# A change to a kernel

A Trainium2 kernel in raw Bass. Each change is traced through the code before it is run; then its result is given, and at the end why.

## The inputs

From the reference program:

~~~python
kernel_name = 'mk_decoder_preln_d2_seqx_r8_d6f03a'
~~~

The reference program's inputs, by name, type and shape:

~~~text
x: float32 [32, 56, 128]
ctx_1024: float32 [32, 1500, 128]
L0_attn_Wq: float32 [128, 128]
L0_attn_Wk: float32 [128, 128]
L0_attn_Wv: float32 [128, 128]
L0_attn_rel_table: float32 [255, 16]
L0_attn_gamma: float32 [128]
L0_attn_beta: float32 [128]
L0_xattn_Wq: float32 [128, 1024]
L0_xattn_bq: float32 [1024]
L0_xattn_Wk: float32 [128, 1024]
L0_xattn_bk: float32 [1024]
L0_xattn_Wv: float32 [128, 1024]
L0_xattn_bv: float32 [1024]
L0_xattn_Wo: float32 [1024, 128]
L0_xattn_bo: float32 [128]
L0_ffn_Wg: float32 [128, 8]
L0_ffn_W1: float32 [8, 128, 512]
L0_ffn_b1: float32 [8, 512]
L0_ffn_W2: float32 [8, 512, 128]
L0_ffn_b2: float32 [8, 128]
L1_attn_k1: float32 [16, 128]
L1_attn_k2: float32 [16, 128]
L1_attn_k3: float32 [16, 128]
L1_attn_a1: float32 [16, 64, 1]
L1_attn_a2: float32 [16, 64, 1]
L1_attn_b1: float32 [16, 64, 1]
L1_attn_b2: float32 [16, 64, 1]
L1_attn_c: float32 [16, 64, 1]
L1_attn_value_weight: float32 [16, 128, 64]
L1_attn_output_weight: float32 [16, 128, 64]
L1_xattn_Wq: float32 [128, 128]
L1_xattn_Wk: float32 [128, 128]
L1_xattn_Wv: float32 [128, 128]
L1_xattn_Wo: float32 [128, 128]
L1_ffn_shared_gate: float32 [256, 128]
L1_ffn_shared_up: float32 [256, 128]
L1_ffn_shared_down: float32 [128, 256]
L1_ffn_gate_w: float32 [8, 128, 256]
L1_ffn_up_w: float32 [8, 128, 256]
L1_ffn_down_w: float32 [8, 256, 128]
L1_ffn_router_w: float32 [8, 128]
L1_ffn_routing_bias: float32 [8]
~~~

## The kernel

This version passes the check below. Parts that the changes do not touch are left out, as marked.

~~~python
import numpy as np
import concourse.bass as bass
from contextlib import ExitStack
from concourse import mybir
ALU = mybir.AluOpType
ACT = mybir.ActivationFunctionType
F32 = mybir.dt.float32
BF16 = mybir.dt.bfloat16
F16 = mybir.dt.float16
AX = mybir.AxisListType.X
B, S, D, H = 32, 56, 128, 16
NT = 16
TP = NT * 128
SK = 1500
KT, NK = 125, 12
ARENA_WORDS = 44900
TWO_PI = 2 * np.pi
class Waits:
    def __init__(self, e):
        self.e, self.had = e, {}
    def wait_ge(self, sem, n):
        if self.had.get(id(sem), 0) < n:
            self.had[id(sem)] = n
            self.e.wait_ge(sem, n)
class Signal:
    def __init__(self, sem, base, step):
        self.sem, self.base, self.step = sem, base, step
    def __call__(self, n):
        return self.sem, self.base + self.step * n
class Stage:
    def __init__(self, **parts):
        self.parts = parts
    def run(self, engine, e, w):
        if engine in self.parts:
            self.parts[engine](e, w)
def decoder(nc, a, out):
    with ExitStack() as ctx:
        def sb(name, shape, dt=F32):
            return ctx.enter_context(nc.sbuf_tensor(name, shape, dt))
        sems = {}
        def signal(name, total, step=1):
            if name not in sems:
                sems[name] = [ctx.enter_context(nc.semaphore(name)), 0]
            s = Signal(sems[name][0], sems[name][1], step)
            sems[name][1] += total * step
            return s
        ps = ctx.enter_context(nc.psum_tensor("ps", [128, 8, 512], F32))
        XR = sb("XR", [128, NT, D])
        ident = sb("ident", [128, 128])
        XT = [sb("XT0", [128, TP]), sb("XT1", [128, TP])]
        ARENA = sb("ARENA", [128, ARENA_WORDS])
        st = sb("st", [128, NT, 6])
        mv = sb("mv", [128, NT, 2])
        rs = sb("rs", [128, NT])
        xn = sb("xn", [128, 4, D])
        mhalf = sb("mhalf", [128, 1])
        place = {}
        def mem(n, dt=F32):
            w = n if dt == F32 else (n + 1) // 2
            place["used"] += w
            assert place["used"] <= ARENA_WORDS, place["used"]
# ... lines 62 to 68 stand in the diff
        def ln_stats(e, w, k, t):
            n = 16 * k + t
# ... lines 71 to 82 stand in the diff
            if n >= 4:
                w.wait_ge(*ln_t(n - 3))
            e.tensor_scalar(xn[:, n % 4, :], XR[:, t, :], mv[:, t, 0:1], rs[:, t:t + 1],
                            ALU.subtract, ALU.mult).then_inc(ln_x.sem, 1)
        def ln_turn(e, w, k, t, bk, free):
            n = 16 * k + t
            w.wait_ge(*id_in(1))
            if free[bk]:
                w.wait_ge(*free[bk])
            w.wait_ge(*ln_x(n + 1))
            e.transpose(ps[:, bk, 0:128], xn[:, n % 4, :], ident[:, :]).then_inc(ln_t.sem, 1)
            free[bk] = ln_out(n + 1)
        def ln_copy(e, w, k, t, bk):
            n = 16 * k + t
            w.wait_ge(*ln_t(n + 1))
            e.copy(XT[k % 2][:, 128 * t:128 * t + 128], ps[:, bk, 0:128]).then_inc(ln_out.sem, 1)
        def final_dve(e, w, k, t):
            ln_stats(e, w, k, t)
            if t:
                ln_scale(e, w, k, t - 1)
            if t == NT - 1:
                ln_scale(e, w, k, t)
        def final_pe(e, w, k, t, free, banks=(7, 7)):
            if t:
                ln_turn(e, w, k, t - 1, banks[(t - 1) % 2], free)
            if t == NT - 1:
                ln_turn(e, w, k, t, banks[t % 2], free)
        def final_act(e, w, k, t, banks=(7, 7)):
            if t:
                ln_copy(e, w, k, t - 1, banks[(t - 1) % 2])
            if t == NT - 1:
                ln_copy(e, w, k, t, banks[t % 2])
        free = [None] * 8
        def first_sp(e, w):
            xv = a["x"].rearrange("(t h) s d -> h s t d", h=2)
            for n in range(4):
                sl = slice(4 * n, 4 * n + 4)
                w.wait_ge(*xr_zero(n + 1))
                for h in range(2):
                    e.dma_start(XR[64 * h:64 * h + S, sl, :], xv[h][:, sl]).then_inc(x_in[n].sem, 16)
                if n == 0:
                    e.dma_start(ident[:, :], a["c_ident"]).then_inc(id_in.sem, 16)
        def first_pool(e, w):
            for n in range(4):
                e.memset(XR[:, 4 * n:4 * n + 4, :], 0.0).then_inc(xr_zero.sem, 1)
            e.memset(mhalf[:, :], -0.5).then_inc(half_set.sem, 1)
        def l0_attn():
            wq, wk, wv = mem(128), mem(128), mem(128)
            gam, bet, hm, pm = mem(128), mem(128), mem(8), mem(128)
            qT, kT = mem(TP), mem(TP)
            Km = mem(2 * 2 * 448).rearrange("p (i b h k) -> p i b h k", i=2, b=2, h=8)
            Vb = mem(B * 144).rearrange("p (b c n) -> p b c n", b=B, c=8)
            relb = mem(8 * 112).rearrange("p (e f k) -> p e f k", e=8, f=2)
            bT = mem(8 * 64).rearrange("p (h n) -> p h n", h=8)
            base = mem(NT * 128).rearrange("p (t c n) -> p t c n", t=NT, c=8)
            E = mem(3 * 896).rearrange("p (i h k) -> p i h k", i=3, h=H)
            PT = mem(2 * 8 * 128).rearrange("p (i h n) -> p i h n", i=2, h=8)
            xd = mem(2 * 448).rearrange("p (i b f s) -> p i b f s", i=2, b=4, f=2)
            mx = mem(3 * 16)
            rc = mem(2 * 16).rearrange("p (i c j) -> p i c j", i=2, c=8)
            o = mem(2 * 128).rearrange("p (i n) -> p i n", i=2)
            y = mem(2 * 128).rearrange("p (i n) -> p i n", i=2)
            xT = XT[0]
            rel_parts = [(ap, f, max(16 * ap, 56 * f), min(16 * ap + 16, 56 * f + 56))
                         for ap in range(7) for f in range(2)]
            rel_parts = [r for r in rel_parts if r[2] < r[3]]
            w_in, gb_in, head_in, par_in = (signal(n, c, 16) for n, c in
                                            (("w_in", 3), ("gb_in", 2), ("head_in", 1), ("par_in", 1)))
            rel_in = signal("rel_in", len(rel_parts), 16)
            bias_zero, rel_t, bias_cp = signal("bias_zero", 1), signal("rel_t", 2), signal("bias_cp", 2)
            q_mm, k_mm, q_cp, k_cp = (signal(n, 4) for n in ("q_mm", "k_mm", "q_cp", "k_cp"))
            doubled, v_mm, v_cp = signal("doubled", 8), signal("v_mm", 8), signal("v_cp", 8)
            v_one, base_mm, base_cp = signal("v_one", 1), signal("base_mm", 4), signal("base_cp", 4)
            heads_p, scored = signal("heads_p", 16), signal("scored", 16)
# ... lines 157 to 163 stand in the diff
                for key in ([("P", t - 1, 0), ("P", t - 1, 1)] if 1 <= t < NT + 1 else []) + \
                        ([("ln", t - 5)] if t >= 5 else []):
                    ring += 1
                    at[key] = 4 + ring % 3 if t < NT + 2 else 1
            def load(e, w):
                for n, dst in (("Wq", wq), ("Wk", wk), ("Wv", wv)):
                    e.dma_start(dst, a["L0_attn_" + n]).then_inc(w_in.sem, 16)
                for n, dst in (("gamma", gam), ("beta", bet)):
                    e.dma_start(dst, a["L0_attn_" + n].rearrange("(o d) -> o d", o=1).broadcast_to([128, 128])) \
                        .then_inc(gb_in.sem, 16)
                e.dma_start(hm, a["c_head"]).then_inc(head_in.sem, 16)
                e.dma_start(pm, a["c_parity"]).then_inc(par_in.sem, 16)
                rt = a["L0_attn_rel_table"]
                for ap, f, lo, hi in rel_parts:
                    src = bass.AP(rt.tensor, (6 - ap) * 16 + 56 * (lo - 16 * ap), [[56, hi - lo], [112, 8], [1, 56]])
                    e.dma_start(relb[lo - 56 * f:hi - 56 * f, :, f, :], src).then_inc(rel_in.sem, 16)
            def prep_pool(e, w):
                e.memset(bT[0:112, :, :], 0.0).then_inc(bias_zero.sem, 1)
            def pe(e, w):
                def scores(t):
                    b0 = 2 * (t % 2)
                    w.wait_ge(*q_cp(t // 4 + 1))
                    w.wait_ge(*free[b0])
                    w.wait_ge(*free[b0 + 1])
                    w.wait_ge(*heads_p(t + 1))
                    for r in range(2):
                        rows = slice(64 * r, 64 * r + 64)
                        for b in range(2):
                            c = 64 * (2 * t + b)
                            m = e.matmul(ps[64 * b:64 * b + 64, b0 + r, 0:448], qT[rows, c:c + 64],
                                         Km[rows, t % 2, b].rearrange("p h k -> p (h k)"), start=True, stop=True)
                    m.then_inc(scored.sem, 1)
                    free[b0] = free[b0 + 1] = shifted(t + 1)
                def project(n):
                    w.wait_ge(*w_in(3))
                    w.wait_ge(*ln_out(4 * n + 4))
                    sl = slice(512 * n, 512 * n + 512)
                    for bk, wt, mm, cp in ((2, wq, q_mm, q_cp), (3, wk, k_mm, k_cp)):
                        if free[bk]:
                            w.wait_ge(*free[bk])
                        e.matmul(ps[:, bk, :], wt, xT[:, sl], start=True, stop=True).then_inc(mm.sem, 1)
                        free[bk] = cp(n + 1)
                    for v in (2 * n, 2 * n + 1):
                        bk = 4 + v % 4
                        w.wait_ge(*doubled(v + 1))
                        if free[bk]:
                            w.wait_ge(*free[bk])
                        for i in range(4):
                            m = e.matmul(ps[0:112, bk, 128 * i:128 * i + 128],
                                         xd[:, v % 2, i].rearrange("p f s -> p (f s)"), wv, start=True, stop=True)
                        m.then_inc(v_mm.sem, 1)
                        free[bk] = v_cp(v + 1)
                for n in range(5):
                    if n < 4:
                        for t in range(4 * n, 4 * n + 4):
                            final_pe(e, w, 0, t, free, (0, 1))
                    if n == 4:
                        w.wait_ge(*rel_in(len(rel_parts)))
                        for half in range(2):
                            bk = 2 + half
                            w.wait_ge(*free[bk])
                            for i in range(4):
                                m = e.transpose(ps[0:112, bk, 56 * i:56 * i + 56],
                                                relb[0:56, 4 * half + i].rearrange("p f k -> p (f k)"), ident[0:56, 0:56])
                            m.then_inc(rel_t.sem, 1)
                            free[bk] = bias_cp(half + 1)
                    if n:
                        project(n - 1)
                scores(0)
                for t in range(NT + 5):
                    if t + 1 < NT:
                        scores(t + 1)
                    if t == 1:
                        w.wait_ge(*v_cp(8))
                        w.wait_ge(*bias_cp(2))
                        for g in range(4):
                            w.wait_ge(*free[4 + g])
                            for c in range(2):
                                for b in range(2):
                                    m = e.matmul(ps[64 * b:64 * b + 64, 4 + g, 256 * c:256 * c + 256], bT[0:112, 2 * g + c, :],
                                                 Vb[0:112, b:B:2, 2 * g + c, 0:16], start=True, stop=True)
                            m.then_inc(base_mm.sem, 1)
                            free[4 + g] = base_cp(g + 1)
                    u = t - 1
                    if 0 <= u < NT:
                        w.wait_ge(*exped(u + 1))
                        for q in range(2):
                            bk = at["P", u, q]
                            w.wait_ge(*free[bk])
                            for k in range(4):
                                pr = 4 * q + k
                                m = e.transpose(ps[0:112, bk, 128 * k:128 * k + 128],
                                                E[:, u % 3, 2 * pr:2 * pr + 2, :].rearrange("p h k -> p (h k)"), ident[:, :])
                            m.then_inc(turned.sem, 1)
                            free[bk] = p_cp(2 * u + q + 1)
                    u = t - 2
                    if 0 <= u < NT:
                        w.wait_ge(*v_one(1))
                        w.wait_ge(*free[7])
                        w.wait_ge(*p_cp(2 * u + 2))
                        for pr in range(8):
                            for b in range(2):
                                n = 144 * (u % 2) + 18 * pr
                                m = e.matmul(ps[64 * b:64 * b + 64, 7, n:n + 18], PT[0:112, u % 2, pr, 64 * b:64 * b + 64],
                                             Vb[0:112, 2 * u + b, pr, :], start=True, stop=True)
                        m.then_inc(applied.sem, 1)
                        free[7] = divided(u + 1)
                    if t >= 5:
                        ln_turn(e, w, 1, t - 5, at["ln", t - 5], free)
                    if t == NT + 1:
                        stages[1].parts["front_pe"](e, w)
            def dve(e, w):
                for n in range(6):
                    if n < 4:
                        w.wait_ge(*x_in[n](2))
                        for t in range(4 * n, 4 * n + 4):
                            final_dve(e, w, 0, t)
                    if n == 4:
                        w.wait_ge(*bias_zero(1))
                        for half in range(2):
                            w.wait_ge(*rel_t(half + 1))
                            for i in range(4):
                                m = e.tensor_copy(bT[0:112, 7 - (4 * half + i), 0:56], ps[0:112, 2 + half, 56 * i:56 * i + 56])
                            m.then_inc(bias_cp.sem, 1)
                    if n >= 2:
                        w.wait_ge(*par_in(1))
                        for v in (2 * n - 4, 2 * n - 3):
                            w.wait_ge(*v_mm(v + 1))
                            e.tensor_tensor(Vb[0:112, 4 * v:4 * v + 4, :, 0:16],
                                            ps[0:112, 4 + v % 4, :].rearrange("p (b c n) -> p b c n", b=4, c=8),
                                            pm[0:112].rearrange("p (c n) -> p c n", c=8).unsqueeze(1)
                                            .broadcast_to([112, 4, 8, 16]), ALU.mult).then_inc(v_cp.sem, 1)
                for t in range(NT + 5):
                    v = t - 3
                    if 0 <= v < NT:
                        pv = ps[:, 7, 144 * (v % 2):144 * (v % 2) + 144].rearrange("p (c n) -> p c n", c=8)
                        w.wait_ge(*applied(v + 1))
                        e.reciprocal(rc[:, v % 2], pv[:, :, 16:18]).then_inc(inverted.sem, 1)
                        if v >= 2:
                            w.wait_ge(*post_y(v - 1))
                        w.wait_ge(*inverted(v + 1))
                        e.tensor_tensor(o[:, v % 2, :].rearrange("p (c j d) -> p c j d", c=8, j=2),
                                        pv[:, :, 0:16].rearrange("p c (j d) -> p c j d", j=2),
                                        rc[:, v % 2].unsqueeze(3).broadcast_to([128, 8, 2, 8]), ALU.mult).then_inc(divided.sem, 1)
                        w.wait_ge(*base_cp(4))
                        w.wait_ge(*divided(v + 1))
                        e.tensor_tensor(o[:, v % 2, :], o[:, v % 2, :], base[:, v].rearrange("p c n -> p (c n)"), ALU.add) \
                            .then_inc(based.sem, 1)
                        w.wait_ge(*based(v + 1))
# ... lines 313 to 320 stand in the diff
                        mxi = mx[:, 16 * i:16 * i + 16].rearrange("p (g j) -> p g j", g=2)
                        w.wait_ge(*scored(t + 1))
                        e.tensor_reduce(mxi, sv, AX, ALU.max).then_inc(maxed.sem, 1)
                        if t >= 3:
                            w.wait_ge(*turned(2 * t - 4))
                        w.wait_ge(*maxed(t + 1))
                        e.tensor_tensor(E[:, i].rearrange("p (g j) k -> p g j k", g=2), sv,
                                        mxi.unsqueeze(3).broadcast_to([128, 2, 8, 56]),
                                        ALU.subtract).then_inc(shifted.sem, 1)
                    if t == 2:
                        stages[1].parts["prep_dve"](e, w)
                    if 4 <= t < NT + 4:
                        w.wait_ge(*added(t - 3))
                        ln_stats(e, w, 1, t - 4)
                    if 0 <= v < NT:
                        if v >= 2:
                            w.wait_ge(*added(v - 1))
                        w.wait_ge(*post_inv(v + 1))
                        e.tensor_scalar(y[:, v % 2, :], o[:, v % 2, :], mv[:, v, 0:1], rs[:, v:v + 1],
                                        ALU.subtract, ALU.mult).then_inc(post_y.sem, 1)
                    if t >= 5:
                        ln_scale(e, w, 1, t - 5)
                    if t == NT + 2:
                        stages[1].parts["front_dve"](e, w)
            def act(e, w):
                for n in range(5):
                    if n < 4:
                        for t in range(4 * n, 4 * n + 4):
                            final_act(e, w, 0, t, (0, 1))
                    if n:
                        b0 = 2
                        sl = slice(512 * n - 512, 512 * n)
                        w.wait_ge(*q_mm(n))
                        e.copy(qT[:, sl], ps[:, b0, :]).then_inc(q_cp.sem, 1)
                        w.wait_ge(*k_mm(n))
                        e.copy(kT[:, sl], ps[:, b0 + 1, :]).then_inc(k_cp.sem, 1)
                for t in range(NT + 5):
                    if t == 1:
                        for g in range(4):
                            w.wait_ge(*base_mm(g + 1))
                            e.copy(base[:, :, 2 * g:2 * g + 2, :].rearrange("p t c n -> p c t n"),
                                   ps[:, 4 + g, :].rearrange("p (c t n) -> p c t n", c=2, t=NT)).then_inc(base_cp.sem, 1)
                    u = t - 1
                    if 0 <= u < NT:
                        for q in range(2):
                            if u >= 2:
                                w.wait_ge(*applied(u - 1))
                            w.wait_ge(*turned(2 * u + q + 1))
                            e.copy(PT[0:112, u % 2, 4 * q:4 * q + 4, :],
                                   ps[0:112, at["P", u, q], :].rearrange("p (k n) -> p k n", k=4)).then_inc(p_cp.sem, 1)
                    if t < NT:
                        w.wait_ge(*shifted(t + 1))
                        e.activation(E[:, t % 3], E[:, t % 3], ACT.Exp, bias=0.0, scale=1.0).then_inc(exped.sem, 1)
                    if t >= 5:
                        ln_copy(e, w, 1, t - 5, at["ln", t - 5])
                    if t == NT + 2:
                        stages[1].parts["front_act"](e, w)
            def pool(e, w):
                def heads(t):
                    w.wait_ge(*head_in(1))
                    w.wait_ge(*k_cp(t // 4 + 1))
                    if t >= 2:
                        w.wait_ge(*scored(t - 1))
                    k = kT[:, 128 * t:128 * t + 128].rearrange("p (b s) -> p b s", b=2)[:, :, 0:56]
                    e.tensor_tensor(Km[:, t % 2], k.unsqueeze(2).broadcast_to([128, 2, 8, 56]),
                                    hm.unsqueeze(1).unsqueeze(3).broadcast_to([128, 2, 8, 56]), ALU.mult).then_inc(heads_p.sem, 1)
                for n in range(5):
                    if n < 4:
                        for t in range(4 * n, 4 * n + 4):
                            ln_power(e, w, 0, t)
                    if n:
                        for v in (2 * n - 2, 2 * n - 1):
                            w.wait_ge(*ln_out(2 * v + 2))
                            if v >= 2:
                                w.wait_ge(*v_mm(v - 1))
                            e.tensor_copy(xd[:, v % 2], xT[:, 256 * v:256 * v + 256].rearrange("p (b s) -> p b s", b=4)[:, :, 0:56]
                                          .unsqueeze(2).broadcast_to([128, 4, 2, 56])).then_inc(doubled.sem, 1)
                    if n == 3:
                        heads(0)
                w.wait_ge(*par_in(1))
                e.tensor_copy(Vb[0:112, :, :, 16:18].rearrange("p b c n -> p (b c) n"),
                              pm[0:112, 0:16:8].unsqueeze(1).broadcast_to([112, B * 8, 2])).then_inc(v_one.sem, 1)
                heads(1)
                for t in range(NT + 5):
                    v = t - 3
# ... lines 406 to 413 stand in the diff
                        stages[1].parts["prep_pool"](e, w)
                    if 0 <= v < NT:
                        w.wait_ge(*gb_in(2))
                        w.wait_ge(*post_y(v + 1))
                        e.tensor_tensor(y[:, v % 2, :], y[:, v % 2, :], gam, ALU.mult).then_inc(post_g.sem, 1)
                        w.wait_ge(*post_g(v + 1))
                        e.tensor_tensor(y[:, v % 2, :], y[:, v % 2, :], bet, ALU.add).then_inc(post_b.sem, 1)
                        w.wait_ge(*post_b(v + 1))
                        e.tensor_tensor(XR[:, v, :], XR[:, v, :], y[:, v % 2, :], ALU.add).then_inc(added.sem, 1)
            return Stage(load=load, prep_pool=prep_pool, pe=pe, dve=dve, act=act, pool=pool,
                         end=lambda: [ln_t(32), ln_x(32), ln_out(32), ln_inv(32)])
        def l0_xattn():
            wq, wk, wv = mem(1024), mem(1024), mem(1024)
            wo = mem(1024).rearrange("p (c n) -> p c n", c=8)
            bq, bk_, bv = mem(8), mem(8), mem(8)
            bo, one1 = mem(128), mem(128)
            msk = mem(448)
            mskb = mem(448, BF16)
            idb = mem(128, BF16)
            ck = mem(B * 56).rearrange("p (b k) -> p b k", b=B)
            E = mem(3 * 1024).rearrange("p (i c r k) -> p i c r k", i=3, c=8, r=2)
            bvr = mem(1024).rearrange("p (c n) -> p c n", c=8)
            xb = mem(128)
            qT = mem(2 * 1024).rearrange("p (i c n) -> p i c n", i=2, c=8)
            kT = mem(2 * 896).rearrange("p (i c b k) -> p i c b k", i=2, c=8, b=2)
            V = mem(2 * 1024).rearrange("p (i b n) -> p i b n", i=2, b=2)
            PT = mem(8 * 128).rearrange("p (c n) -> p c n", c=8)
            CT = mem(8 * 128).rearrange("p (c n) -> p c n", c=8)
            mx, sm, rc = (mem(3 * 16).rearrange("p (i c r) -> p i c r", i=3, c=8) for _ in range(3))
            xT = XT[1]
            p = "L0_xattn_"
            loads = [(wq, a[p + "Wq"]), (wk, a[p + "Wk"]), (wv, a[p + "Wv"]),
                     (wo, a[p + "Wo"].rearrange("(c p) n -> p c n", p=128)),
                     (bq, a[p + "bq"]), (bk_, a[p + "bk"]), (bv, a[p + "bv"]),
                     (bo[0:1, :], a[p + "bo"].rearrange("(o n) -> o n", o=1)), (msk, a["c_causal"]),
                     (ck, a["ctxT"][:, :, 0:56].rearrange("b p k -> p b k"))]
            T_BANK, Q_BANK, C_BANK, K_BANK, O_BANK, LN_BANK, V_BANK = 2, 4, 6, 2, 4, 5, 6
            xw_in = signal("xw_in", len(loads), 16)
            one_set, pad_zero, consts = signal("one_set", 1), signal("pad_zero", 1), signal("consts", 2)
            bv_wide, xb_mm, xb_cp = signal("bv_wide", 1), signal("xb_mm", 1), signal("xb_cp", 1)
            q_mm, k_mm, q_cp, k_cp = (signal(n, NT) for n in ("q_mm", "k_mm", "q_cp", "k_cp"))
            v_mm, v_cp = signal("v_mm", B), signal("v_cp", B)
            scored, maxed, shifted, exped = (signal(n, 16) for n in ("scored", "maxed", "shifted", "exped"))
            summed, inverted, divided = signal("summed", 16), signal("inverted", 16), signal("divided", 16)
            turned, p_cp = signal("turned", 32), signal("p_cp", 32)
            applied, c_cp = signal("applied", 32), signal("c_cp", 32)
            projected, joined, added = signal("projected", 16), signal("joined", 16), signal("added", 16)
            def load(e, w):
                for dst, src in loads:
                    e.dma_start(dst, src).then_inc(xw_in.sem, 16)
            def prep_pool(e, w):
                e.memset(one1[0:1, :], 1.0).then_inc(one_set.sem, 1)
                e.memset(E, 0.0).then_inc(pad_zero.sem, 1)
            def prep_dve(e, w):
                w.wait_ge(*xw_in(len(loads)))
                e.tensor_scalar(mskb, msk, 8.0, None, ALU.mult).then_inc(consts.sem, 1)
                w.wait_ge(*id_in(1))
                e.tensor_copy(idb, ident[:, :]).then_inc(consts.sem, 1)
                e.tensor_copy(bvr, bv.unsqueeze(2).broadcast_to([128, 8, 128])).then_inc(bv_wide.sem, 1)
            def pe_queries(e, w, t):
                w.wait_ge(*ln_out(16 + t + 1))
                for c in range(8):
                    w.wait_ge(*free[Q_BANK + c // 4])
                    m = e.matmul(ps[:, Q_BANK + c // 4, 128 * (c % 4):128 * (c % 4) + 128], wq[:, 128 * c:128 * c + 128],
                                 xT[:, 128 * t:128 * t + 128], start=True, stop=True)
                m.then_inc(q_mm.sem, 1)
                free[Q_BANK] = free[Q_BANK + 1] = q_cp(t + 1)
            def pe_keys(e, w, t):
                for c in range(8):
                    w.wait_ge(*free[K_BANK + c // 4])
                    m = e.matmul(ps[:, K_BANK + c // 4, 112 * (c % 4):112 * (c % 4) + 112], wk[:, 128 * c:128 * c + 128],
                                 ck[:, 2 * t:2 * t + 2, :], start=True, stop=True)
                m.then_inc(k_mm.sem, 1)
                free[K_BANK] = free[K_BANK + 1] = k_cp(t + 1)
            def pe_values(e, w, t):
                wr = wv.rearrange("p (c r d) -> p r c d", c=8, r=2)
                for b in range(2):
                    w.wait_ge(*free[V_BANK + b])
                    for r in range(2):
                        m = e.matmul(ps[64 * r:64 * r + 56, V_BANK + b, :], ck[:, 2 * t + b, :], wr[:, r],
# ... lines 494 to 572 left out
            def dve_queries(e, w, t):
# ... lines 574 to 576 left out
                e.tensor_tensor(qT[:, t % 2], ps[:, Q_BANK:Q_BANK + 2, :].rearrange("p g (c n) -> p (g c) n", c=4),
                                bq.unsqueeze(2).broadcast_to([128, 8, 128]), ALU.add).then_inc(q_cp.sem, 1)
            def dve_keys(e, w, t):
# ... lines 580 to 582 left out
                e.tensor_tensor(kT[:, t % 2].rearrange("p (g c) b k -> p g c (b k)", g=2),
                                ps[:, K_BANK:K_BANK + 2, 0:448].rearrange("p g (c n) -> p g c n", c=4),
                                bk_.rearrange("p (g c) -> p g c", g=2).unsqueeze(3).broadcast_to([128, 2, 4, 112]),
                                ALU.add).then_inc(k_cp.sem, 1)
# ... lines 587 to 589 left out
            def dve(e, w):
                queries, keys = (lambda t, f=f: f(e, w, t) for f in (dve_queries, dve_keys))
                for t in range(NT + 2):
# ... lines 593 to 606 left out
                    if t < NT:
                        w.wait_ge(*exped(t + 1))
                        e.tensor_reduce(sm[:, i], Ei, AX, ALU.add).then_inc(summed.sem, 1)
# ... lines 610 to 615 left out
                    if 1 <= t <= NT:
                        w.wait_ge(*added(t))
                        w.wait_ge(*projected(t))
                        e.tensor_tensor(XR[:, t - 1, :], ps[:, O_BANK, 0:128], XR[:, t - 1, :], ALU.add).then_inc(joined.sem, 1)
                        w.wait_ge(*joined(t))
                        ln_stats(e, w, 2, t - 1)
# ... lines 622 to 633 left out
            def act(e, w):
                for t in range(NT + 2):
# ... lines 636 to 642 left out
                    if t < NT:
                        w.wait_ge(*shifted(t + 1))
                        e.activation(E[:, t % 3, :, :, 0:56], E[:, t % 3, :, :, 0:56], ACT.Exp, bias=0.0, scale=0.125) \
# ... lines 646 to 657 left out
            def pool(e, w):
                w.wait_ge(*xb_cp(1))
                for t in range(NT):
                    e.tensor_tensor(XR[:, t, :], XR[:, t, :], xb, ALU.add).then_inc(added.sem, 1)
# ... lines 662 to 670 left out
            return Stage(load=load, prep_pool=prep_pool, prep_dve=prep_dve, front_pe=front_pe, front_dve=front_dve,
                         front_act=front_act, pe=pe, dve=dve, act=act, pool=pool,
                         end=lambda: [ln_t(48), ln_x(48), ln_out(48), ln_inv(48)])
# ... lines 674 to 685 left out
        def top1(e, w, L, M, t1, t8, L2, rev, best):
# ... lines 687 to 689 left out
            e.tensor_tensor(L2, t8, L, ALU.add).then_inc(best.sem, 1)
# ... lines 691 to 695 left out
        def experts(xT, order, nchunk, up, down, bias, gate, W, final, due, mid_pe, mid_dve, chores):
# ... lines 697 to 791 left out
            def act(e, w):
                nb = 0
                for k in range(K + 1):
                    if k < K:
                        x = order[k % ne]
                        for c in range(nchunk):
                            if gate:
# ... lines 799 to 801 left out
                                e.activation(sg[:, c % 2, :], ps[:, nb % 4, 0:448], ACT.Silu, bias=0.0, scale=1.0) \
                                    .then_inc(gated.sem, 1)
                                nb += 2
                            else:
# ... lines 806 to 808 left out
                                e.activation(hT[:, k % 2, c, :], ps[:, nb % 4, 0:448], ACT.Gelu, bias=bias(x, c), scale=1.0) \
                                    .then_inc(gated.sem, 1)
                                nb += 1
                    if k >= 1:
# ... lines 813 to 819 left out
                        else:
                            e.activation(Y[:, j % NY, :], ps[:, 4 + j % 2, 0:448], ACT.Identity, bias=bias(order[i], None),
                                         scale=1.0).then_inc(y_cp.sem, 1)
# ... lines 823 to 830 left out
            def dve(e, w):
# ... lines 832 to 846 left out
                def add(j):
                    n, i = divmod(j, ne)
                    if i:
# ... lines 850 to 853 left out
                        e.tensor_tensor(o, o, dense(Y[:, j % NY, :]), ALU.add).then_inc(summed.sem, 1)
                    if n and i == 2:
                        rows(n - 1)
                def rows(n):
                    r = XR[:, 4 * n:4 * n + 4, :]
                    w.wait_ge(*acc_turn(n + 1))
                    e.tensor_tensor(r, ps[:, 6, :].rearrange("p (t n) -> p t n", t=4), r, ALU.add).then_inc(acc_add.sem, 1)
# ... lines 861 to 865 left out
                for k in range(K + 1):
# ... lines 867 to 876 left out
                    while done < min(due(k), K):
                        weigh(done)
                        if done:
                            add(done - 1)
# ... lines 881 to 883 left out
                add(K - 1)
# ... lines 885 to 891 left out
        def l0_ffn():
# ... lines 893 to 961 left out
            def dve(e, w):
# ... lines 963 to 970 left out
                e.tensor_reduce(t2, G, AX, ALU.add).then_inc(gates.sem, 1)
# ... lines 972 to 986 left out
                e.tensor_tensor(K1, K1, K2, ALU.add).then_inc(kept.sem, 1)
                e.tensor_tensor(t8, M1, M2, ALU.add).then_inc(weigh.sem, 1)
# ... lines 989 to 991 left out
                e.tensor_reduce(t3, t8, AX, ALU.add).then_inc(weigh.sem, 1)
                w.wait_ge(*weigh(3))
                e.tensor_scalar(t3, t3, 1e-9, None, ALU.add).then_inc(weigh.sem, 1)
# ... lines 995 to 1002 left out
            def act(e, w):
                w.wait_ge(*gates(2))
                e.activation(G, G, ACT.Exp, bias=0.0, scale=1.0).then_inc(gate_exp.sem, 1)
# ... lines 1006 to 1008 left out
            return Stage(load=load, prep_pool=prep_pool, prep_dve=prep_dve, pe=pe, dve=dve, act=act, pool=pool, sp=x_sp,
                         end=lambda: [ln_t(64), ln_x(64), ln_out(64), ln_inv(64)])
        def l1_attn():
# ... lines 1012 to 1051 left out
            def chore_dve(e, w, i):
# ... lines 1053 to 1056 left out
                if part == 0:
                    w.wait_ge(*a1_in(len(loads)))
                    w.wait_ge(*a2_in(3 + 2 * r))
                    e.scalar_tensor_tensor(ar, A_, nv, ar, ALU.mult, ALU.add).then_inc(angle.sem, 1)
                    w.wait_ge(*angle(5 * r + 1))
                    e.tensor_scalar(ai, ar, 1.0 / TWO_PI, 12582912.0, ALU.mult, ALU.add).then_inc(angle.sem, 1)
                    w.wait_ge(*angle(5 * r + 2))
                    e.tensor_scalar(ai, ai, 12582912.0, None, ALU.subtract).then_inc(angle.sem, 1)
                elif part == 1:
                    w.wait_ge(*angle(5 * r + 3))
                    e.scalar_tensor_tensor(ar, ai, -6.28125, ar, ALU.mult, ALU.add).then_inc(angle.sem, 1)
                    w.wait_ge(*angle(5 * r + 4))
                    e.scalar_tensor_tensor(ar, ai, -(TWO_PI - 6.28125), ar, ALU.mult, ALU.add).then_inc(angle.sem, 1)
                    w.wait_ge(*angle(5 * r + 5))
                    e.tensor_scalar(ar, ar, 3.1415925, -3.1415925, ALU.min, ALU.max).then_inc(p2_clip.sem, 1)
                else:
# ... lines 1073 to 1075 left out
                    e.tensor_reduce(Pk, h16(ar), AX, ALU.add).then_inc(total.sem, 1)
            def chore_act(e, w, i):
                r, part = divmod(i, 3)
                if r < 2 and part == 1:
                    w.wait_ge(*p2_clip(r + 1))
                    e.activation(ar, ar, ACT.Sin, bias=0.0, scale=1.0).then_inc(sine.sem, 1)
# ... lines 1082 to 1145 left out
            def dve(e, w):
# ... lines 1147 to 1151 left out
                e.tensor_tensor(zg[:, :, :, 0:16], zs[:, :, :, 0:16], P1.unsqueeze(1).unsqueeze(1).broadcast_to([128, 2, 8, 16]),
                                ALU.add).then_inc(z_step.sem, 1)
# ... lines 1154 to 1156 left out
                for t in range(NT + 4):
# ... lines 1158 to 1165 left out
                    if t == 0:
# ... lines 1167 to 1174 left out
                        e.tensor_tensor(den, den, diag, ALU.add).then_inc(d_step.sem, 1)
# ... lines 1176 to 1181 left out
                    if 0 <= u < NT:
# ... lines 1183 to 1190 left out
                        e.tensor_tensor(O[:, u % 2], O[:, u % 2], O2, ALU.add).then_inc(o_add.sem, 1)
                    u = t - 3
                    if 0 <= u < NT:
                        w.wait_ge(*projected(u + 1))
                        e.tensor_tensor(XR[:, u, :], ps[:, X_BANK, 0:128], XR[:, u, :], ALU.add).then_inc(joined.sem, 1)
                        w.wait_ge(*joined(u + 1))
                        ln_stats(e, w, 4, u)
                    stages[4].parts["early_dve"](e, w, t)
            def act(e, w):
                w.wait_ge(*p2_clip(3))
                e.activation(P2, P2, ACT.Exp, bias=0.0, scale=1.0).then_inc(p2_exp.sem, 1)
                w.wait_ge(*z_step(3))
                e.activation(z, z, ACT.Exp, bias=0.0, scale=1.0).then_inc(z_exp.sem, 1)
# ... lines 1204 to 1222 left out
            def pool(e, w):
                between = stages[4].parts["between"]
                for t in range(NT + 3):
# ... lines 1226 to 1233 left out
                    if t >= 3:
                        ln_power(e, w, 4, t - 3)
                        between.append(ln_inv(64 + t - 3 + 1))
# ... lines 1237 to 1241 left out
            return Stage(load=load, load_rest=load_rest, chore_dve=chore_dve, chore_act=chore_act, sp=sp, pe=pe, dve=dve, act=act, pool=pool,
                         end=lambda: [ln_t(80), ln_x(80), ln_out(80), ln_inv(80)])
        def l1_xattn():
# ... lines 1245 to 1294 left out
            k_cp, k_cos, k_sum, k_hi, k_lo = (signal("k_" + n, 3 * B) for n in ("cp", "cos", "sum", "hi", "lo"))
# ... lines 1296 to 1438 left out
            def sp_step(e, w, step):
                kind, b = step[:2]
                if kind == "query" and b in (0, 3):
# ... lines 1442 to 1444 left out
                    for k, src in enumerate((Qh, Ql)):
# ... lines 1446 to 1601 left out
            def dve_step(e, w, step):
                kind, b = step[:2]
                b1 = at.get(step)
                if kind == "query":
# ... lines 1606 to 1615 left out
                    e.tensor_tensor(Q[:, sl], Q[:, sl], Qt, ALU.add).then_inc(q_step.sem, 1)
# ... lines 1617 to 1650 left out
                elif kind == "full":
# ... lines 1652 to 1655 left out
                    e.tensor_tensor(Q1[:, b % 2, :], ps[:, b1, 0:448], Q0[:, b % 3].rearrange("p g j s -> p (g j s)"),
                                    ALU.add).then_inc(q_full.sem, 1)
# ... lines 1658 to 1669 left out
                elif kind == "out":
                    t = step[1]
                    w.wait_ge(*projected(t + 1))
                    e.tensor_tensor(XR[:, t, :], ps[:, b1, 0:128], XR[:, t, :], ALU.add).then_inc(joined.sem, 1)
# ... lines 1674 to 1684 left out
            def act_step(e, w, step):
# ... lines 1686 to 1708 left out
                elif kind == "score":
# ... lines 1710 to 1713 left out
                    for h in range(2):
                        w.wait_ge(*scored(2 * n + h + 1))
                        e.activation(Pb[0:KT, n % NP_, 448 * h:448 * h + 448], ps[0:KT, b1[h], 0:448], ACT.Exp,
                                     bias=0.0, scale=1.0).then_inc(exped.sem, 1)
# ... lines 1718 to 1748 left out
            def pool_step(e, w, step):
# ... lines 1750 to 1765 left out
                if kind in ("blend", "total"):
                    n = 3 * b + step[2]
                    w.wait_ge(*k_cos(n + 1))
                    e.tensor_tensor(T1[:, n % 3, :], T1[:, n % 3, :], T2, ALU.add).then_inc(k_sum.sem, 1)
# ... lines 1770 to 1783 left out
                elif kind == "norm":
                    ln_power(e, w, 5, step[1])
                    between.append(ln_inv(80 + step[1] + 1))
# ... lines 1787 to 1795 left out
            return Stage(load=load, chore_pool=chore_pool, between=between, early_sp=early_sp, early_pe=early_pe, early_dve=early_dve,
                         early_act=early_act, early_pool=early_pool, sp=sp, pe=pe, dve=dve, act=act, pool=pool,
                         end=lambda: [ln_t(96), ln_x(96), ln_out(96), ln_inv(96), joined(NT)])
        def l1_ffn():
# ... lines 1800 to 1823 left out
            def mid_dve(e, w, k):
                if k == 0:
                    one_hot(e, w, L2, M2, t1, t8, rev, best, 7)
                if k == 1:
                    e.tensor_tensor(t8, M1, M2, ALU.add).then_inc(weigh.sem, 1)
# ... lines 1829 to 1831 left out
                    e.tensor_reduce(t1, L, AX, ALU.add).then_inc(weigh.sem, 1)
# ... lines 1833 to 1855 left out
            def dve(e, w):
                w.wait_ge(*f1_in(len(loads)))
                w.wait_ge(*routed(1))
                e.tensor_tensor(L, ps[:, 6, 0:128].rearrange("p (t e) -> p t e", t=NT),
                                rb.unsqueeze(1).broadcast_to([128, NT, 8]), ALU.add).then_inc(logits.sem, 1)
                w.wait_ge(*logit_exp(1))
                e.tensor_scalar(L, L, 1.0, None, ALU.add).then_inc(logits.sem, 1)
# ... lines 1863 to 1867 left out
            def act(e, w):
                w.wait_ge(*logits(1))
                e.activation(L, L, ACT.Exp, bias=0.0, scale=-1.0).then_inc(logit_exp.sem, 1)
# ... lines 1871 to 1874 left out
        for k, f in enumerate((l0_attn, l0_xattn, l0_ffn, l1_attn, l1_xattn, l1_ffn)):
            place.update(used=642 if k == 5 else 0, low=k % 2 == 0 or k == 5)
            stages.append(f())
        def program(engine, e, w):
            for k, s in enumerate(stages):
# ... lines 1880 to 1913 left out
def constants():
# ... lines 1915 to 1929 left out
    inv = (1.0 / np.float32(10000.0) ** (np.arange(0, 8, 2, dtype=np.float32) / 8)).astype(np.float32)
    fr = np.outer(np.arange(SK, dtype=np.float32), inv).astype(np.float32)
# ... lines 1932 to 1990 left out
~~~

## The check

Each version is built for the chip and then run in the instruction-level simulator with its race detector on. The run must end, and the outputs must be finite and agree with the reference within bounds. A version can fail by a data race, a semaphore race, a deadlock, NaN or inf, wrong values, a read of memory that it has not written, or a refusal by the build. The simulator fills memory that was never written with NaN and refuses most reads of bytes that still belong to an earlier tile.

## Change 1, to the kernel above

~~~diff
--- before.py
+++ after.py
@@ -62,7 +62,7 @@
             o = place["used"] - w if place["low"] else ARENA_WORDS - place["used"]
             v = ARENA[:, o:o + w]
             return v if dt == F32 else v.bitcast(dt)
-        ln_sum, ln_var, ln_eps = signal("ln_sum", 96), signal("ln_var", 96), signal("ln_eps", 96)
+        ln_sum, ln_var = signal("ln_sum", 96), signal("ln_var", 96)
         ln_inv, ln_x, ln_t, ln_out = (signal("ln_" + n, 96) for n in ("inv", "x", "t", "out"))
         xr_zero, half_set = signal("xr_zero", 4), signal("half_set", 1)
         x_in, id_in = [signal("x_in%d" % n, 2, 16) for n in range(4)], signal("id_in", 1, 16)
@@ -71,12 +71,10 @@
             e.bn_stats(st[:, t, :], XR[:, t, :]).then_inc(ln_sum.sem, 1)
             w.wait_ge(*ln_sum(n + 1))
             e.bn_aggr(mv[:, t, :], st[:, t, :]).then_inc(ln_var.sem, 1)
-            w.wait_ge(*ln_var(n + 1))
-            e.tensor_scalar(rs[:, t:t + 1], mv[:, t, 1:2], 1e-5, None, ALU.add).then_inc(ln_eps.sem, 1)
         def ln_power(e, w, k, t):
             w.wait_ge(*half_set(1))
-            w.wait_ge(*ln_eps(16 * k + t + 1))
-            e.tensor_tensor(rs[:, t:t + 1], rs[:, t:t + 1], mhalf[:, 0:1], ALU.pow).then_inc(ln_inv.sem, 1)
+            w.wait_ge(*ln_var(16 * k + t + 1))
+            e.scalar_tensor_tensor(rs[:, t:t + 1], mv[:, t, 1:2], 1e-5, mhalf[:, 0:1], ALU.add, ALU.pow).then_inc(ln_inv.sem, 1)
         def ln_scale(e, w, k, t):
             n = 16 * k + t
             w.wait_ge(*ln_inv(n + 1))
@@ -157,7 +155,7 @@
             maxed, shifted, exped = signal("maxed", 16), signal("shifted", 16), signal("exped", 16)
             turned, p_cp, applied = signal("turned", 32), signal("p_cp", 32), signal("applied", 16)
             inverted, divided, based = signal("inverted", 16), signal("divided", 16), signal("based", 16)
-            post_sum, post_var, post_eps, post_inv = (signal("post_" + n, 16) for n in ("sum", "var", "eps", "inv"))
+            post_sum, post_var, post_inv = (signal("post_" + n, 16) for n in ("sum", "var", "inv"))
             post_y, post_g, post_b, added = (signal(n, 16) for n in ("post_y", "post_g", "post_b", "added"))
             ring, at = 0, {}
             for t in range(NT + 5):
@@ -313,8 +311,6 @@
                         e.bn_stats(st[:, v, :], o[:, v % 2, :]).then_inc(post_sum.sem, 1)
                         w.wait_ge(*post_sum(v + 1))
                         e.bn_aggr(mv[:, v, :], st[:, v, :]).then_inc(post_var.sem, 1)
-                        w.wait_ge(*post_var(v + 1))
-                        e.tensor_scalar(rs[:, v:v + 1], mv[:, v, 1:2], 1e-3, None, ALU.add).then_inc(post_eps.sem, 1)
                     if t < NT:
                         i, b0 = t % 3, 2 * (t % 2)
                         sv = ps[:, b0:b0 + 2, 0:448].rearrange("p g (j k) -> p g j k", j=8)
@@ -406,8 +402,8 @@
                     if t + 2 < NT:
                         heads(t + 2)
                     if 0 <= v < NT:
-                        w.wait_ge(*post_eps(v + 1))
-                        e.tensor_tensor(rs[:, v:v + 1], rs[:, v:v + 1], mhalf[:, 0:1], ALU.pow).then_inc(post_inv.sem, 1)
+                        w.wait_ge(*post_var(v + 1))
+                        e.scalar_tensor_tensor(rs[:, v:v + 1], mv[:, v, 1:2], 1e-3, mhalf[:, 0:1], ALU.add, ALU.pow).then_inc(post_inv.sem, 1)
                     if 4 <= t < NT + 4:
                         ln_power(e, w, 1, t - 4)
                     if t == NT:
~~~

### Trace

1. The diff, hunk by hunk.
 - Signals: `ln_eps` (96) is removed; `ln_sum` and `ln_var` stay at 96 each.
 - `ln_stats` (Vector): the wait on `ln_var` and the add of 1e-5 into `rs[:, t:t+1]` are removed.
 - `ln_power` (GpSimd): it now waits on `ln_var(16*k+t+1)` and issues `scalar_tensor_tensor` from `mv[:, t, 1:2]` and `mhalf` into `rs[:, t:t+1]`.
 - `l0_attn` signals: `post_eps` is removed.
 - Vector post-norm: the wait on `post_var` and the add of 1e-3 are removed.
 - GpSimd post-norm: it waits on `post_var(v+1)` and issues the same new instruction with 1e-3.

2. Removed names. The printed users of `ln_eps` and `post_eps` were the four edited places. The printed stage `end` lists name `ln_t, ln_x, ln_out, ln_inv` and, in one case, `joined`. No printed line keeps a dead name. Two semaphores fewer cannot exhaust the supply.

3. Counts. For k=0, t=0, bn_aggr takes `ln_var` to 1 and GpSimd waits for 1. At k=2, t=7, n=39 and both sides use 40. At k=5, t=15 both use 96. For the post-norm, v=0 gives 1 and v=15 gives 16. Each increment still sits on bn_aggr, one per call. The old GpSimd wait was for the eps add. The new one is for the instruction that writes the variance, so the read of `mv[:, t, 1:2]` is behind its writer by a completion increment. This closes.

4. Who writes `rs` before it is read? It is now written only by GpSimd. `ln_scale` reads `rs[:, t:t+1]` after `w.wait_ge(*ln_inv(n + 1))`, and the post-norm `y` instruction reads it after `post_inv(v + 1)`. Both increments sit on the new instruction. Column t is complete before its read, so no unwritten bytes are read.

5. Does the removed wait on `ln_var` leave a Vector read of `mv` unordered? `ln_scale` reads `mv[:, t, 0:1]`, written by bn_aggr on the same engine. The Trainium skill's VectorE page warns that the drain does not make a same-engine read after write safe. The order must come from a semaphore. Vector waits for `ln_inv(n+1)`, which follows GpSimd's wait for `ln_var(n+1)`, which follows bn_aggr. The chain covers `mv` transitively. For the post-norm, `post_inv(v+1)` follows `post_var(v+1)` in the same way. This closes by causality through GpSimd.

6. Can a later bn_aggr overwrite `mv[t]` while GpSimd still reads it? This read is new. In `l0_attn`, v=0: the k=0 GpSimd read of `mv[0]` ends before `ln_inv` reaches 1. Vector passes that value in `ln_scale(0,0)`, before the post-norm bn_aggr at t=3. The post-norm read of `mv[0]` ends at `post_inv` 1, on which Vector waits for `y` at t=3. At t=4 Vector waits `added(1)` and then runs `ln_stats(1, 0)`. GpSimd reads again, and `ln_scale(1, 0)` at t=5 waits `ln_inv(17)`. For v=7 the trips are t=10, 11, 12; for v=15 they are 18, 19, 20. The last trip index is NT+4=20, so it is reached. Between stages, `ln_inv(32)` is in the `end` list. No overwrite meets a live read.

7. Can GpSimd write `rs[t]` while Vector still reads the old value? Formerly Vector itself rewrote `rs`. In trip t=4, `ln_power(1,0)` writes `rs[0]`; the last reader is the post-norm `y` of v=0. GpSimd waited `post_y(1)` at t=3 before multiplying by `gam`, so the reader is complete. For the post-norm write at t=3, the older reader is `ln_scale(0,0)`. `ln_x(1)` completion precedes the transpose, the copy and the later score chain, and Vector's FIFO carries much later instructions before `post_var(1)`. For k=2, the reader `ln_scale(1,t)` is covered by `ln_x(32)` in the stage end. This is ordered as well.

8. Deadlock. GpSimd at t=v+3 needs `post_var(v+1)`, which Vector issues early in its trip v+3, before waiting on `post_inv`. `ln_power(1, t-4)` needs Vector's `ln_stats` at trip t, which precedes its wait on `post_inv` in that trip. The GpSimd order is post-norm power first, then `ln_power`, and Vector's order supplies both without a later GpSimd result. The wait `added(t-3)` was produced in GpSimd's preceding trip. No cycle appears.

9. Values. The passing call `scalar_tensor_tensor(ar, A_, nv, ar, ALU.mult, ALU.add)` fixes the argument order as output, first input, scalar, second input, first op, second op. The new call yields (variance + 1e-5) to the power -0.5, or with 1e-3. The replaced pair computed the same. `mv` column 1 has stride 2 across t but is `[128, 1]` here, and `mhalf` is `[128, 1]`, so shapes agree. `half_set(1)` is awaited in `ln_power(0,0)` before any post-norm use on GpSimd.

10. Is the instruction legal on GpSimd? All operands are fp32 in SBUF, so the PSUM prohibition is not touched. The quadrant rule concerns Vector, and all start partitions are 0 anyway. Yet every printed GpSimd instruction in this kernel is `memset`, `tensor_copy` or `tensor_tensor`; every printed `scalar_tensor_tensor` and `tensor_scalar` is on Vector. The Trainium skill's GPSIMD page names `tensor_tensor`, `iota`, `memset` and `tensor_copy` as ordinary work and does not say whether the fused three-input form is accepted, with `pow` as its second op. The VectorE page mentions `scalar_tensor_tensor` as an instruction the back end checks for Vector operand placement. This stays open: the builder's acceptance of this opcode on this engine is established by no printed line.

11. Weighing. Ordering, counts and arithmetic close. The riskiest new access is GpSimd's read of `mv[:, t, 1:2]`, closed by `w.wait_ge(*ln_var(16 * k + t + 1))` before it and by `ln_scale`'s wait on `ln_inv` behind it. The one exposure is the engine legality of step 10, which would be met at build time before anything runs. The forecast is a narrow lean toward a pass, with a build refusal as the main alternative.

Verdict before the run: it passes the check (chance of passing: 56 in 100).

### Result

The version was refused by the build.

~~~text
ValueError: I-22698: Engine Pool is invalid for TensorScalarPtr instruction. Must be DVE. A scalar_tensor_tensor runs only on the Vector engine (DVE), and the compiler refuses the program. Use nc.vector.scalar_tensor_tensor
  line 1881, in program: s.run(engine, e, w)
  line 35, in run: self.parts[engine](e, w)
  line 386, in pool: ln_power(e, w, 0, t)
  line 77, in ln_power: e.scalar_tensor_tensor(rs[:, t:t + 1], mv[:, t, 1:2], 1e-5, mhalf[:, 0:1], ALU.add, ALU.pow).then_inc(ln_inv.sem, 1)
~~~

## Trying a fix

Step 10 left this open: the message refuses Pool for `scalar_tensor_tensor`, at line 77 through `ln_power`. The post-norm line, 1e-3 to `post_inv`, repeats the slip. Both need Pool instructions already accepted: `tensor_tensor` add, a wait, `tensor_tensor` pow, keeping the epsilon add off Vector.

~~~diff
--- before.py
+++ after.py
@@ -54,5 +54,5 @@
         rs = sb("rs", [128, NT])
         xn = sb("xn", [128, 4, D])
-        mhalf = sb("mhalf", [128, 1])
+        mhalf = sb("mhalf", [128, 3])
         place = {}
         def mem(n, dt=F32):
@@ -63,7 +63,7 @@
             v = ARENA[:, o:o + w]
             return v if dt == F32 else v.bitcast(dt)
-        ln_sum, ln_var = signal("ln_sum", 96), signal("ln_var", 96)
+        ln_sum, ln_var, ln_eps = signal("ln_sum", 96), signal("ln_var", 96), signal("ln_eps", 96)
         ln_inv, ln_x, ln_t, ln_out = (signal("ln_" + n, 96) for n in ("inv", "x", "t", "out"))
-        xr_zero, half_set = signal("xr_zero", 4), signal("half_set", 1)
+        xr_zero, half_set = signal("xr_zero", 4), signal("half_set", 3)
         x_in, id_in = [signal("x_in%d" % n, 2, 16) for n in range(4)], signal("id_in", 1, 16)
         def ln_stats(e, w, k, t):
@@ -73,7 +73,9 @@
             e.bn_aggr(mv[:, t, :], st[:, t, :]).then_inc(ln_var.sem, 1)
         def ln_power(e, w, k, t):
-            w.wait_ge(*half_set(1))
+            w.wait_ge(*half_set(3))
             w.wait_ge(*ln_var(16 * k + t + 1))
-            e.scalar_tensor_tensor(rs[:, t:t + 1], mv[:, t, 1:2], 1e-5, mhalf[:, 0:1], ALU.add, ALU.pow).then_inc(ln_inv.sem, 1)
+            e.tensor_tensor(rs[:, t:t + 1], mv[:, t, 1:2], mhalf[:, 1:2], ALU.add).then_inc(ln_eps.sem, 1)
+            w.wait_ge(*ln_eps(16 * k + t + 1))
+            e.tensor_tensor(rs[:, t:t + 1], rs[:, t:t + 1], mhalf[:, 0:1], ALU.pow).then_inc(ln_inv.sem, 1)
         def ln_scale(e, w, k, t):
             n = 16 * k + t
@@ -124,5 +126,7 @@
             for n in range(4):
                 e.memset(XR[:, 4 * n:4 * n + 4, :], 0.0).then_inc(xr_zero.sem, 1)
-            e.memset(mhalf[:, :], -0.5).then_inc(half_set.sem, 1)
+            e.memset(mhalf[:, 0:1], -0.5).then_inc(half_set.sem, 1)
+            e.memset(mhalf[:, 1:2], 1e-5).then_inc(half_set.sem, 1)
+            e.memset(mhalf[:, 2:3], 1e-3).then_inc(half_set.sem, 1)
         def l0_attn():
             wq, wk, wv = mem(128), mem(128), mem(128)
@@ -156,5 +160,5 @@
             turned, p_cp, applied = signal("turned", 32), signal("p_cp", 32), signal("applied", 16)
             inverted, divided, based = signal("inverted", 16), signal("divided", 16), signal("based", 16)
-            post_sum, post_var, post_inv = (signal("post_" + n, 16) for n in ("sum", "var", "inv"))
+            post_sum, post_var, post_eps, post_inv = (signal("post_" + n, 16) for n in ("sum", "var", "eps", "inv"))
             post_y, post_g, post_b, added = (signal(n, 16) for n in ("post_y", "post_g", "post_b", "added"))
             ring, at = 0, {}
@@ -404,5 +408,7 @@
                     if 0 <= v < NT:
                         w.wait_ge(*post_var(v + 1))
-                        e.scalar_tensor_tensor(rs[:, v:v + 1], mv[:, v, 1:2], 1e-3, mhalf[:, 0:1], ALU.add, ALU.pow).then_inc(post_inv.sem, 1)
+                        e.tensor_tensor(rs[:, v:v + 1], mv[:, v, 1:2], mhalf[:, 2:3], ALU.add).then_inc(post_eps.sem, 1)
+                        w.wait_ge(*post_eps(v + 1))
+                        e.tensor_tensor(rs[:, v:v + 1], rs[:, v:v + 1], mhalf[:, 0:1], ALU.pow).then_inc(post_inv.sem, 1)
                     if 4 <= t < NT + 4:
                         ln_power(e, w, 1, t - 4)
~~~

Both refused lines become `tensor_tensor` add and pow, each printed on GpSimd in the passing kernel. The add and pow are ordered by `ln_eps` or `post_eps`, raised by GpSimd itself, so no cycle arises. `half_set` counts three column fills, and the semaphore count returns to the passing kernel's. `mhalf` grows by 8 bytes per partition. The main risk is a hidden race on `rs` or `mv` in a left-out stage, now that GpSimd writes and reads them. Chance of passing: 86 in 100.

The patched version passed the check.

The run confirms that the builder takes both `tensor_tensor` forms on GpSimd and that the check finds no fault in the result; the patched version was not run on a chip. The patch cures the fault. The epsilon adds and their waits stay off Vector, but the fusion is given up: each power is again two instructions with a wait between them, and two semaphores return. The post-norm hunk was not tested alone. The try says that GpSimd now writes and reads `rs` and `mv`: it wrote and read `rs` before the change too. New are its read of `mv`, which it never writes, and its write of the epsilon sum into `rs`.

## Why change 1 failed

The deciding rule is one of instruction form and engine: `scalar_tensor_tensor` belongs to the Vector engine, whatever its operands, counts and waits. It comes from the build's own message. Before the change, the plain add stood on Vector and only a two-input power on GpSimd, so no fused form reached that queue. The build stopped at the first call, in `ln_power`, so the try's "Both refused lines" says more than was shown: a refusal of the post-norm line follows from the message's rule but was not run.

On a chip. The build refuses this version, so no program exists and nothing reaches a chip.

The trace in hindsight. Step 10 reached the deciding place and left it open. Step 11 then leaned toward a pass, which assumed without support that the builder takes the fused form on Pool.

The printed evidence pointed the other way. The original kernel split the work: `tensor_scalar(..., 1e-5, None, ALU.add)` on Vector, then a plain `tensor_tensor` with `ALU.pow` on GpSimd. The list of placement checks that step 10 cites settles nothing about Pool, since by the Trainium skill's VectorE page it also names `tensor_tensor`, which this kernel runs on GpSimd. The split is a sign and no proof.

Step 7 is also loose. It names `ln_x(1)`, the transpose and the copy without GpSimd's own wait behind them, and then adds that Vector's FIFO carries later instructions. The chain is enough without it: `ln_x(1)`, the transpose, the copy that raises `ln_out`, and then GpSimd's own `w.wait_ge(*ln_out(2 * v + 2))`, which comes before its first post-norm power. The patched version rests on the same chain, since its GpSimd add writes `rs` too.

To carry over. When a change gives an engine an instruction form that it did not run before, check the form against that engine before the waits and the arithmetic: `scalar_tensor_tensor` is accepted only on the Vector engine. A form that the printed code never uses on that queue deserves more weight than a note that the question stays open.
